# A change to a kernel

A Trainium2 kernel in raw Bass for eight cores. Each change is traced through the code before it is run; then its result is given, and at the end why.

## The inputs

From the reference program:

~~~python
kernel_name = 'mk_seq_preln_d1_jaxref_2048_41bc7e'
def setup_inputs(seed: int = 0):
    np.random.seed(seed)
    _w = jnp.asarray
    def _L0_attn_setup():
        import jax, jax.numpy as jnp
        import numpy as np
        B, S, DIM = (2, 2048, 2048)
        H, HD = (16, 128)
        WIN = 512
        ROPE_BASE = 10000.0
        INIT_STD = 0.02
        def _rope(x, cos, sin):
            x1 = x[..., 0::2]
            x2 = x[..., 1::2]
            c = cos[None, None]
            s = sin[None, None]
            r1 = x1 * c - x2 * s
            r2 = x1 * s + x2 * c
            return jnp.stack([r1, r2], axis=-1).reshape(x.shape)
        key = jax.random.key(seed)
        ks = jax.random.split(key, 5)
        x = jax.random.normal(ks[0], (B, S, DIM), dtype=jnp.float32)
        Wq = jax.random.normal(ks[1], (DIM, DIM), dtype=jnp.float32) * INIT_STD
        Wk = jax.random.normal(ks[2], (DIM, DIM), dtype=jnp.float32) * INIT_STD
        Wv = jax.random.normal(ks[3], (DIM, DIM), dtype=jnp.float32) * INIT_STD
        Wo = jax.random.normal(ks[4], (DIM, DIM), dtype=jnp.float32) * INIT_STD
        return {'x': x, 'Wq': Wq, 'Wk': Wk, 'Wv': Wv, 'Wo': Wo}
    _L0_attn_in = _L0_attn_setup()
    def _L0_ffn_setup():
        import jax, jax.numpy as jnp
        import numpy as np
        key = jax.random.key(seed)
        k1, k2, k3, k4, k5 = jax.random.split(key, 5)
        B, L, H, N = (2, 2048, 2048, 8192)
        x = jax.random.normal(k1, (B, L, H), dtype=jnp.float32)
        W0 = jax.random.normal(k2, (N, H), dtype=jnp.float32) * (1.0 / np.sqrt(H))
        bias0 = jax.random.normal(k3, (N,), dtype=jnp.float32) * 0.02
        W1 = jax.random.normal(k4, (H, N), dtype=jnp.float32) * (1.0 / np.sqrt(N))
        bias1 = jax.random.normal(k5, (H,), dtype=jnp.float32) * 0.02
        return {'x': x, 'W0': W0, 'bias0': bias0, 'W1': W1, 'bias1': bias1}
    _L0_ffn_in = _L0_ffn_setup()
    _d = {
        "L0_attn_x": _L0_attn_in["x"],
        "L0_attn_Wq": _L0_attn_in["Wq"],
        "L0_attn_Wk": _L0_attn_in["Wk"],
        "L0_attn_Wv": _L0_attn_in["Wv"],
        "L0_attn_Wo": _L0_attn_in["Wo"],
        "L0_ffn_W0": _L0_ffn_in["W0"],
        "L0_ffn_bias0": _L0_ffn_in["bias0"],
        "L0_ffn_W1": _L0_ffn_in["W1"],
        "L0_ffn_bias1": _L0_ffn_in["bias1"],
    }
    _x0 = _d["L0_attn_x"]
    _d["L0_attn_x"] = jax.random.normal(jax.random.fold_in(jax.random.key(seed), 1), (2, 8192, 2048), dtype=_x0.dtype)
    del _x0
    return _d
~~~

## The kernel

This version passes the check below. Parts that the changes do not touch are left out, as marked.

~~~python
import numpy as np
import ml_dtypes
from contextlib import ExitStack
import concourse.bass as bass
import concourse.mybir as mybir
from concourse.bass_utils import run_bass_kernel_spmd
F32 = mybir.dt.float32
F16 = mybir.dt.float16
BF16 = mybir.dt.bfloat16
AF = mybir.ActivationFunctionType
OP = mybir.AluOpType
AX = mybir.AxisListType
BF = ml_dtypes.bfloat16
B, S, D, H, HD, WIN = 2, 8192, 2048, 16, 128, 512
TOWN = 2048
CTX = TOWN + WIN
NI = D // 128
NT0 = CTX // 128
DFF = 8192
SCALE = float(HD) ** -0.5
NEGM = -1.0e9
EPS = 1e-5
DMA_SCRATCH = 16384
NPROJ = 224
NWO = 64
NQ = 4 * (NPROJ + NWO)
NSTEP = 256
NGRP = 64
NPAIR = 72
def item(i):
    u, r = divmod(i, 28)
    if r < 4:
        return u, 0, "kkvv"[r], r % 2
    b, r = divmod(r - 4, 6)
    return u, b + 1, "kkqqvv"[r], r % 2
def pair_of(i):
    u, r = divmod(i, 28)
    if r < 4:
        return 9 * u
    b, r = divmod(r - 4, 6)
    return 9 * u + 1 + 2 * b + r // 2
def step(s):
    u, r = divmod(s, 32)
    return u, 1 + r // 8, (r // 4) % 2, r % 4
def table(keys):
    t = {}
    for n, q in keys:
        t.setdefault(q, []).append(n)
    return t
S_KEY = [44 + (7 * s) // 2 + max(0, 16 - s // 4) for s in range(NSTEP)]
T_KEY = [k + 6 for k in S_KEY]
G_KEY = [T_KEY[4 * g + 3] + 2 for g in range(NGRP)]
V_KEY = [k + 4 for k in G_KEY]
PAIR_LAST = [i for i in range(NPROJ) if item(i)[2] != "v" and item(i)[3] == 1]
R_KEY = [4 * i + 10 for i in PAIR_LAST]
NTWO = 12
TR_KEY = ([-20, -15, -10, -5] + [4 * t for t in range(8)]
          + [32, 37, 42, 47, 52, 58, 64, 70])
TR_GAP = [0] * NTWO + [3] * (NT0 - NTWO)
def wq(t):
    return 4 * NPROJ + 16 * t
L2T_ITEM = [max(4 * t + 12, 20 + 2 * t) for t in range(8)]
L2T_KEY = [4 * (NPROJ + w) for w in L2T_ITEM]
T_S = table(enumerate(S_KEY))
T_T = table(enumerate(T_KEY))
T_G = table(enumerate(G_KEY))
T_V = table(enumerate(V_KEY))
T_M = table((s, k + 1) for s, k in enumerate(S_KEY))
T_X = table((s, k + 2) for s, k in enumerate(S_KEY))
T_N = table((s, k + 3) for s, k in enumerate(S_KEY))
T_C = table((s, k + 1) for s, k in enumerate(T_KEY))
T_O = table((g, k + 2) for g, k in enumerate(V_KEY))
T_OST = table((g, k + 3) for g, k in enumerate(V_KEY))
T_EV = table((i, 4 * i + 4) for i in range(NPROJ))
T_SW = table((r, 4 * i + 5) for r, i in enumerate(PAIR_LAST))
T_RM = table(enumerate(R_KEY))
T_RA = table((r, k + 1) for r, k in enumerate(R_KEY))
T_TR = [table((t, k + r * TR_GAP[t]) for t, k in enumerate(TR_KEY))
        for r in range(2)]
T_TE = [table((t, k + (2 if t < NTWO else 1 + 3 * r))
              for t, k in enumerate(TR_KEY)) for r in range(2)]
T_ST = table((t, k - 5) for t, k in enumerate(TR_KEY))
T_NM = table((t, k - 4) for t, k in enumerate(TR_KEY))
T_LN = table((t, k - 3) for t, k in enumerate(TR_KEY))
T_YA = table((w, 4 * (NPROJ + w) + 4) for w in range(NWO))
T_YS = table((w, 4 * (NPROJ + w) + 5) for w in range(NWO))
T_NM2 = table((t, wq(t) + 22) for t in range(16))
T_LN2 = table((t, wq(t) + 23) for t in range(16))
T_YST = table((t, wq(t) + 20) for t in range(16))
T_LST = table((t, wq(t) + 27) for t in range(16))
T_XL = table((t, max(wq(t) - 28, 0 if t == 0 else 4 * NPROJ + 1))
             for t in range(16))
T_LL = table((t, max(wq(t) + 28, L2T_KEY[t] - 12 if t < 2 else
# ... lines 94 to 96 left out
T_TSUM = table([(0, L2T_KEY[7] + 4)])
Q0, Q1 = -26, NQ + 32
F2U = []
def visits(op, group, p0, p1):
    F2U.extend((op, t, p0, p1 - p0) for t in group)
GA, GB = (0, 1, 2, 3), (4, 5, 6, 7)
# ... lines 103 to 109 left out
NPOS = 64
# ... lines 111 to 126 left out
Y_ADD, Y_NEXT = {}, {}
# ... lines 128 to 133 left out
def build_nc():
    nc = bass.Bass("TRN2", target_bir_lowering=False,
                   dynamic_dma_scratch_size=DMA_SCRATCH)
    def dram_in(name, shape, dtype=F32):
        return nc.dram_tensor(name, shape, dtype, kind="ExternalInput").ap()
    def dram_tmp(name, shape, dtype):
        return nc.dram_tensor(name, shape, dtype, kind="Internal").ap()
# ... lines 141 to 156 left out
    y_sp = dram_tmp("y_sp", [TOWN, D], F32)
    l2_sp = dram_tmp("l2_sp", [TOWN, D], F16)
    g_sp = dram_tmp("g_sp", [8 * 128, 32 * 640], F16)
    out = nc.dram_tensor("out", [TOWN, D], F32, kind="ExternalOutput").ap()
    FB = (nc.sbuf_base + 31) // 32 * 32
    def at(name, shape, dt, off):
        return nc.alloc_sbuf_tensor_at(name, shape, dt, offset=FB + off)
# ... lines 164 to 166 left out
    xb = [at(f"xb{j}", [128, D], F32, 106496 + 8192 * j) for j in range(3)]
    kr = [at(f"kr{b}", [128, 1024], F16, 131072 + 2048 * b) for b in range(5)]
    vr = [at(f"vr{b}", [128, 1024], F16, 141312 + 2048 * b) for b in range(5)]
    qr = [at(f"qr{b}", [128, 1024], F16, 151552 + 2048 * b) for b in range(4)]
    ccs = at("ccs", [128, CTX], F16, 159744)
    sss = at("sss", [128, CTX], F16, 164864)
    pb = [at(f"pb{j}", [128, 512], F16, 169984 + 1024 * j) for j in range(4)]
    pt = [at(f"pt{j}", [128, 2048], F16, 174080 + 4096 * j) for j in range(2)]
    ptb = [at(f"ptb{j}", [128, 512], F16, 182272 + 1024 * j) for j in range(2)]
    ost = [at(f"ost{j}", [128, 512], F16, 184320 + 1024 * j) for j in range(4)]
    eb = [at(f"er{j}", [128, 1024], F16, 190464 + 2048 * j) for j in range(3)]
    es = [at(f"es{j}", [128, 1024], F16, 196608 + 2048 * j) for j in range(3)]
    lnb = [at(f"lnb{j}", [128, D], F16, 202752 + 4096 * j) for j in range(2)]
    wo = [at(f"wo{c}", [128, 8192], F16, 16384 * c) for c in range(4)]
    oT = [at("oT0", [128, 8192], F16, 81920), at("oT1", [128, 8192], F16, 114688)]
    yb = [at(f"yb{j}", [128, D], F32, o) for j, o in
          enumerate((98304, 106496, 65536, 73728))]
    xop = [at("xop0", [128, 7 * 4096], F16, 131072),
           at("xop1", [128, 7 * 4096], F16, 0)]
    w0r = [at(f"w0r{j}", [128, 16 * 512], F16, 81920 + 16384 * j)
# ... lines 187 to 205 left out
    idh = at("idh_s", [128, 128], F16, 210944)
# ... lines 207 to 215 left out
    rstdl, nmean, eps_t = sm[:, 8:10], sm[:, 10:12], sm[:, 12:13]
    sums, nmax, rec = sm[:, 16:20], sm[:, 20:24], sm[:, 24:28]
    ctx = ExitStack()
    with ctx:
        pk = ctx.enter_context(nc.psum_tensor("pk", [128, 3072], F32))
        ptr = [ctx.enter_context(nc.psum_tensor(f"ptr{j}", [128, 1024], F16))
               for j in range(2)]
        fs = {n: ctx.enter_context(nc.semaphore(n)) for n in (
            "sCst", "sRec", "sEps", "sTab", "sMsk", "sBn", "sAg", "sRs", "sNm", "sLn", "sTr",
            "sTe0", "sTe1", "sItem", "sEv", "sRm", "sRope", "sS", "sPc",
            "sMax", "sExp", "sNorm", "sT", "sPTc", "sG", "sPV", "sO", "sYe",
            "sL2T", "sXeD", "sXeA", "sXt", "sB0", "sW0S", "sF1P", "sF1E",
            "sF1A", "sGsum", "sGst0", "sGst1", "sAS", "sW1S", "sF2P",
            "sF2E", "sB1L", "sFin")}
        def sems(name, n):
            return [ctx.enter_context(nc.semaphore(f"{name}{j}"))
                    for j in range(n)]
        sX, sXp = sems("sX", 3), sems("sXp", 3)
        sWK, sWV, sWQ = sems("sWK", 2), sems("sWV", 2), sems("sWQ", 2)
        sSw, sOst, sOT, sWo = sems("sSw", 3), sems("sOst", 4), sems("sOT", 2), sems("sWo", 4)
        sXw, sYs, sLs, sLL = sems("sXw", 4), sems("sYs", 4), sems("sLs", 2), sems("sLL", 2)
        sW0L, sW1L, sA = sems("sW0L", 3), sems("sW1L", NW1), sems("sA", 3)
        sY, sOut = sems("sY", 8), sems("sOut", 8)
        def sc_bank(s):
            return pk[:, (s % 2) * 512:(s % 2) * 512 + 512]
        def dg_part(s):
            return pk[:, 1024 + (s % 4) * 128:1024 + (s % 4) * 128 + 128]
        def pj_bank(i):
            c = (3, 5)[i % 2] * 512
            return pk[:, c:c + 512]
        pv_bank = pk[:, 2048:2560]
        def tr_bank(t, r):
            return ptr[1 if r == 1 and t < NTWO else 0]
        def pe_transpose(tn, t, r):
            if r == 0:
# ... lines 251 to 262 left out
            for j in range(8):
                ins = tn.transpose(
                    tr_bank(t, r)[:, j * 128:(j + 1) * 128],
                    lnb[t % 2][:, (8 * r + j) * 128:(8 * r + j + 1) * 128],
                    idh[:])
            ins.then_inc(fs["sTr"], 1)
        def pe_proj(tn, i, q):
            u, b, kind, half = item(i)
            w = wb[u % 2]["kvq".index(kind)]
            if q == 0:
                if i >= 2:
                    tn.wait_ge(fs["sEv"], i - 1)
                if half == 0 and b <= 1:
                    ws = {"k": sWK, "v": sWV, "q": sWQ}[kind]
# ... lines 277 to 298 left out
            if q == 3:
                ins.then_inc(fs["sItem"], 1)
        def pe_wo(tn, w, q):
            t, c = divmod(w, 4)
            b = t // 4
            if q == 0:
                if w < 2:
                    tn.wait_ge(fs["sEv"], NPROJ + w - 1)
                else:
                    tn.wait_ge(fs["sYe"], w - 1)
                if w < 4:
                    tn.wait_ge(sWo[c], 16)
                if w % 16 == 0:
                    tn.wait_ge(sOT[b % 2], 32 * (b // 2 + 1))
            bank = pj_bank(NPROJ + w)
            ins = None
            for h in range(4 * q, 4 * q + 4):
                o = h * 512 + (t % 4) * 128
                ins = tn.matmul(bank, oT[b % 2][:, o:o + 128],
                                wo[c][:, h * 512:(h + 1) * 512],
                                start=(h == 0), stop=(h == 15))
            if q == 3:
                ins.then_inc(fs["sItem"], 1)
        def pe_scores(tn, s):
            u, b, h, qc = step(s)
            r = 9 * u + 2 * b
            if s % 8 == 0:
                tn.wait_ge(fs["sRope"], r + 1)
            if s == 0:
                tn.wait_ge(fs["sMsk"], 5 * 16)
            if s >= 2:
                tn.wait_ge(fs["sExp"], s - 1)
            bank = sc_bank(s)
            q = qr[b - 1][:, h * 512 + qc * 128:h * 512 + (qc + 1) * 128]
            n1 = 512 - 128 * qc
            k0, k1 = h * 512 + qc * 128, h * 512
            if b == 1:
                tn.matmul(bank[:, 0:n1], mrow[:, :],
                          one[:, :].unsqueeze(1).broadcast_to([1, n1 // 32, 32]),
                          start=True, stop=False)
            tn.matmul(bank[:, 0:n1], q, kr[b - 1][:, k0:k0 + n1],
                      start=(b > 1), stop=True)
            if qc > 0:
                tn.matmul(bank[:, n1:512], q, kr[b][:, k1:k1 + 128 * qc],
                          start=True, stop=True)
            if s >= 1:
                tn.wait_ge(fs["sPc"], s)
            tn.matmul(dg_part(s), q, kr[b][:, k0:k0 + 128],
                      start=True, stop=True).then_inc(fs["sS"], 1)
        def pe_ptrans(tn, s):
            tn.wait_ge(fs["sNorm"], s + 1)
            if s >= 1:
                tn.wait_ge(fs["sPTc"], s)
            ins = None
            for j in range(4):
                c = (s % 2) * 512 + j * 128
                ins = tn.transpose(ptr[1][:, c:c + 128],
                                   pb[s % 4][:, j * 128:(j + 1) * 128], idh[:])
            ins.then_inc(fs["sT"], 1)
        def pe_pv(tn, g):
            u, b, h, _ = step(4 * g)
            tn.wait_ge(fs["sG"], 2 * g + 2)
            if g >= 1:
                tn.wait_ge(fs["sO"], g)
            if h == 0:
                tn.wait_ge(fs["sEv"], 28 * u + 6 * b + 4)
            ins = None
            for qc in range(4):
                for j in range(5):
                    kt = qc + j
                    v = vr[b - 1 + kt // 4]
                    c = (kt % 4) * 256 + h * 128
                    if j < 4:
                        p = pt[g % 2][:, qc * 512 + j * 128:
                                      qc * 512 + (j + 1) * 128]
                    else:
                        p = ptb[g % 2][:, qc * 128:(qc + 1) * 128]
                    ins = tn.matmul(pv_bank[:, qc * 128:(qc + 1) * 128],
                                    v[:, c:c + 128], p,
                                    start=(j == 0), stop=(j == 4))
            ins.then_inc(fs["sPV"], 1)
        def act_rstd(sc, n):
            j = n % 2
            sc.wait_ge(fs["sNm"], n + 1)
            sc.activation(rstdl[:, j:j + 1], aggr[:, 2 * j + 1:2 * j + 2],
                          AF.Ln, bias=eps_t).then_inc(fs["sRs"], 1)
            sc.wait_ge(fs["sRs"], 3 * n + 1)
            sc.activation(rstd[:, j:j + 1], rstdl[:, j:j + 1], AF.Exp,
                          scale=-0.5).then_inc(fs["sRs"], 1)
            sc.wait_ge(fs["sRs"], 3 * n + 2)
            sc.activation(nmr[:, j:j + 1], nmean[:, j:j + 1], AF.Identity,
                          scale=rstd[:, j:j + 1]).then_inc(fs["sRs"], 1)
            sc.wait_ge(fs["sRs"], 3 * n + 3)
        def act_norm(sc, t):
            act_rstd(sc, t)
            if t >= 2:
                sc.wait_ge(fs["sTr"], 2 * t - 2)
            sc.activation(lnb[t % 2][:], xb[t % 3][:], AF.Identity,
                          scale=rstd[:, t % 2:t % 2 + 1],
                          bias=nmr[:, t % 2:t % 2 + 1]).then_inc(fs["sLn"], 1)
        def ln1_dst(t, r):
            b, j = divmod(t, 4)
            return ln1T[b][:, :].rearrange("p (k c) -> p k c", k=16)[
                :, 8 * r:8 * r + 8, j * 128:(j + 1) * 128]
        def act_tevac(sc, t):
            sc.wait_ge(fs["sTr"], 2 * t + 2)
            sc.copy(ln1_dst(t, 1), tr_bank(t, 1)[:, :].rearrange(
                "p (k c) -> p k c", k=8)).then_inc(fs["sTe1"], 1)
        def act_item(sc, i):
            u, b, kind, half = item(i)
            sc.wait_ge(fs["sItem"], i + 1)
            if kind == "v":
                if u >= 1:
                    sc.wait_ge(fs["sPV"], 8 * (u - 1) + min(2 * b + 2, 8))
                dst = vr[b][:, half * 512:(half + 1) * 512]
                sc.copy(dst, pj_bank(i)).then_inc(fs["sEv"], 1)
            else:
                r = pair_of(i)
                if r >= 3:
                    sc.wait_ge(fs["sRope"], r - 2)
                dst = eb[r % 3][:, half * 512:(half + 1) * 512]
                sc.activation(dst, pj_bank(i), AF.Copy,
                              scale=SCALE if kind == "q" else 1.0
                              ).then_inc(fs["sEv"], 1)
        def act_exp(sc, s):
            sc.wait_ge(fs["sMax"], s + 1)
            if s >= 4:
                sc.wait_ge(fs["sT"], s - 3)
            j = s % 4
            sc.activation(pb[j][:], sc_bank(s), AF.Exp,
                          bias=nmax[:, j:j + 1], accum_out=sums[:, j:j + 1]
                          ).then_inc(fs["sExp"], 1)
        def act_ptcopy(sc, s):
            g, qc = divmod(s, 4)
            sc.wait_ge(fs["sT"], s + 1)
            if qc == 0 and g >= 2:
                sc.wait_ge(fs["sPV"], g - 1)
            sc.copy(pt[g % 2][:, qc * 512:(qc + 1) * 512],
                    ptr[1][:, (s % 2) * 512:(s % 2) * 512 + 512]
                    ).then_inc(fs["sPTc"], 1)
        def act_out(sc, g):
            sc.wait_ge(fs["sPV"], g + 1)
            if g >= 4:
                sc.wait_ge(sOst[g % 4], 16 * (g // 4))
            sc.copy(ost[g % 4][:], pv_bank).then_inc(fs["sO"], 1)
        def act_norm2(sc, t):
            act_rstd(sc, NT0 + t)
            if t >= 2:
                sc.wait_ge(sLs[t % 2], 16 * (t // 2))
            sc.activation(lnb[t % 2][:], yb[t % 4][:], AF.Identity,
                          scale=rstd[:, t % 2:t % 2 + 1],
                          bias=nmr[:, t % 2:t % 2 + 1]).then_inc(fs["sLn"], 1)
        def dve_stats(v, n, k, src):
            if k == 0 and n >= 2:
                v.wait_ge(fs["sLn"], n - 1)
            c = (n % 2) * 24 + k * 6
            v.bn_stats(stats[:, c:c + 6], src).then_inc(fs["sBn"], 1)
        def dve_chain(v, n):
            j = n % 2
            v.wait_ge(fs["sBn"], 4 * n + 4)
            v.bn_aggr(aggr[:, 2 * j:2 * j + 2], stats[:, 24 * j:24 * j + 24]
                      ).then_inc(fs["sAg"], 1)
            v.wait_ge(fs["sAg"], n + 1)
            v.tensor_scalar(nmean[:, j:j + 1], aggr[:, 2 * j:2 * j + 1],
                            -1.0, None, OP.mult).then_inc(fs["sNm"], 1)
        def dve_tevac(v, t):
            v.wait_ge(fs["sTr"], 2 * t + 1)
            v.tensor_copy(ln1_dst(t, 0), ptr[0][:, :].rearrange(
                "p (k c) -> p k c", k=8)).then_inc(fs["sTe0"], 1)
        def rope_cols(r):
            u, n = divmod(r, 9)
            b = (n + 1) // 2
            return u, b, n > 0 and n % 2 == 0
        def dve_rope_mul(v, r):
            u, b, isq = rope_cols(r)
            v.wait_ge(sSw[r % 3], 32 * (r // 3 + 1))
            if r == 0:
                v.wait_ge(fs["sTab"], 32)
            e = eb[r % 3][:, :].rearrange("p (h c) -> p h c", h=2)
            w = es[r % 3][:, :].rearrange("p (h c) -> p h c", h=2)
            cb = ccs[:, b * 512:(b + 1) * 512].unsqueeze(1).broadcast_to(
                [128, 2, 512])
            sb = sss[:, b * 512:(b + 1) * 512].unsqueeze(1).broadcast_to(
                [128, 2, 512])
            v.tensor_tensor(w, w, sb, OP.mult).then_inc(fs["sRm"], 1)
            v.tensor_tensor(e, e, cb, OP.mult).then_inc(fs["sRm"], 1)
        def dve_rope_add(v, r):
            u, b, isq = rope_cols(r)
            v.wait_ge(fs["sRm"], 2 * r + 2)
            if u >= 1:
                n = 8 * b if isq else min(8 * b + 8, 32)
                v.wait_ge(fs["sS"], 32 * (u - 1) + n)
            dst = qr[b - 1] if isq else kr[b]
            v.tensor_tensor(dst[:], eb[r % 3][:], es[r % 3][:], OP.add
                            ).then_inc(fs["sRope"], 1)
        def dve_merge(v, s):
            v.wait_ge(fs["sS"], s + 1)
            bank = sc_bank(s)
            v.copy_predicated(bank[:, 0:128], pm[:], dg_part(s)
                              ).then_inc(fs["sPc"], 1)
        def dve_max(v, s):
            v.wait_ge(fs["sPc"], s + 1)
            v.tensor_reduce(nmax[:, s % 4:s % 4 + 1], sc_bank(s), AX.X, OP.max,
                            negate=True).then_inc(fs["sMax"], 1)
        def dve_pnorm(v, s):
            j = s % 4
            v.wait_ge(fs["sExp"], s + 1)
            v.reciprocal(rec[:, j:j + 1], sums[:, j:j + 1]
                         ).then_inc(fs["sRec"], 1)
            v.wait_ge(fs["sRec"], s + 1)
            v.tensor_scalar(pb[j][:], pb[j][:], rec[:, j:j + 1], None,
                            OP.mult).then_inc(fs["sNorm"], 1)
        def dve_tri(v, g):
            v.wait_ge(fs["sPTc"], 4 * g + 4)
            src = pt[g % 2][:, :].rearrange("p (q c) -> p q c", q=4)[:, :, 0:128]
            dst = ptb[g % 2][:, :].rearrange("p (q c) -> p q c", q=4)
            le = mle[:, :].unsqueeze(1).broadcast_to([128, 4, 128])
            gt = mgt[:, :].unsqueeze(1).broadcast_to([128, 4, 128])
            v.tensor_tensor(dst, src, le, OP.mult).then_inc(fs["sG"], 1)
            v.wait_ge(fs["sG"], 2 * g + 1)
            v.tensor_tensor(src, src, gt, OP.mult).then_inc(fs["sG"], 1)
        def dve_yadd(v, w):
            t, c = divmod(w, 4)
            v.wait_ge(fs["sItem"], NPROJ + w + 1)
            if c == 0:
                v.wait_ge(sXw[t % 4], 16 * (t // 4 + 1))
            y = yb[t % 4][:, c * 512:(c + 1) * 512]
            v.tensor_tensor(y, y, pj_bank(NPROJ + w), OP.add
                            ).then_inc(fs["sYe"], 1)
        def dve_ystat(v, w):
            t, c = divmod(w, 4)
            v.wait_ge(fs["sYe"], w + 1)
            dve_stats(v, NT0 + t, c, yb[t % 4][:, c * 512:(c + 1) * 512])
        def sp_swap(s, r):
            s.wait_ge(fs["sEv"], PAIR_LAST[r] + 1)
            s.dma_start(es[r % 3][0:64, :], eb[r % 3][64:128, :]
                        ).then_inc(sSw[r % 3], 16)
            s.dma_start(es[r % 3][64:128, :], eb[r % 3][0:64, :]
                        ).then_inc(sSw[r % 3], 16)
        def sp_ostore(s, g):
            u, b, h, _ = step(4 * g)
            s.wait_ge(fs["sO"], g + 1)
            c = (2 * u + h) * 512
            s.dma_start(o_sp[(b - 1) * 128:b * 128, c:c + 512], ost[g % 4][:]
                        ).then_inc(sOst[g % 4], 16)
        def pool_oload(s, b, part):
            g = (48 if part == 0 else 56) + 2 * (b - 1)
            for gg in (g, g + 1):
                s.wait_ge(sOst[gg % 4], 16 * (gg // 4 + 1))
            if part == 0:
                s.wait_ge(fs["sItem"], (196, 224, 240, 256)[b - 1])
            c0, c1 = (0, 14 * 512) if part == 0 else (14 * 512, 8192)
            s.dma_start(oT[(b - 1) % 2][:, c0:c1],
                        o_sp[(b - 1) * 128:b * 128, c0:c1]
                        ).then_inc(sOT[(b - 1) % 2], 16)
        def sp_xload(s, t):
            if t < 4:
                s.wait_ge(fs["sItem"], 196 if t == 0 else 224)
            else:
                s.wait_ge(sYs[t % 4], 16 * (t // 4))
                s.wait_ge(fs["sLn"], NT0 + t - 3)
            s.dma_start(yb[t % 4][:],
                        x_ctx[WIN + t * 128:WIN + (t + 1) * 128, :]
                        ).then_inc(sXw[t % 4], 16)
        def sp_ystore(s, t):
            s.wait_ge(fs["sYe"], 4 * t + 4)
            s.dma_start(y_sp[t * 128:(t + 1) * 128, :], yb[t % 4][:]
                        ).then_inc(sYs[t % 4], 16)
        def sp_l2store(s, t):
            s.wait_ge(fs["sLn"], NT0 + t + 1)
            s.dma_start(l2_sp[t * 128:(t + 1) * 128, :], lnb[t % 2][:]
                        ).then_inc(sLs[t % 2], 16)
        def load_l2(s, t):
            s.wait_ge(sLs[t % 2], 16 * (t // 2 + 1))
            if t < 2:
                s.wait_ge(fs["sRope"], NPAIR)
            else:
                s.wait_ge(fs["sL2T"], 2 * (t - 1))
            s.dma_start(l2b[t % 2][:], l2_sp[t * 128:(t + 1) * 128, :]
                        ).then_inc(sLL[t % 2], 16)
        def bank(u, which):
            c = ((u % 2) * 3 + "XYZ".index(which)) * 512
            return pk[:, c:c + 512]
        def xblk(tp, blk):
            return xop[tp][:, blk * 4096:(blk + 1) * 4096]
        B11, B12, B21, B22, T1, T2, T4 = range(7)
        T3 = B12
        def w0raw(u, kh, nh):
            g = u // 2
            return w0r[g % 3][:, :].rearrange(
                "p (k n) -> p k n", n=512)[
                :, kh * 8:(kh + 1) * 8,
                (u % 2) * 256 + nh * 128:(u % 2) * 256 + (nh + 1) * 128]
        def w0sum(u, i):
            return w0s[u % 2][:, i * 1024:(i + 1) * 1024].rearrange(
                "p (k n) -> p k n", n=128)
        def gblk(u, blk):
            return gst[u % 2][:, :].rearrange(
                "p (i b c) -> p i b c", b=5, c=128)[:, :, blk, :]
# ... lines 598 to 600 left out
        def ablk(u, blk):
            nk = F2U[u][3]
            return aq[u % 3][:, 0:nk * 640].rearrange(
                "p (k b c) -> p k b c", b=5, c=128)[:, :, blk, :]
        def asblk(u, i):
            nk = F2U[u][3]
            return asum[u % 2][i][:, 0:nk * 128].rearrange(
                "p (k c) -> p k c", c=128)
        def alhs(u, blk, k):
            if blk >= S2:
                return asum[u % 2][blk - S2][:, k * 128:(k + 1) * 128]
            c = k * 640 + blk * 128
            return aq[u % 3][:, c:c + 128]
        def w1blk(pos, blk, n=1):
            return w1s[pos % NW1][:, blk * 512:(blk + n) * 512]
        def eacc(t8, i, n=1):
            return ebuf[t8][:, i * 512:(i + n) * 512]
# ... lines 618 to 621 left out
        def load_a(s, u):
            op, t8, p0, nk = F2U[u]
            st = p0 - 32 * op
            s.dma_start(aq[u % 3][:, 0:nk * 640].rearrange(
                "p (m c) -> p m c", c=640),
                gv[t8, :, st:st + nk, :]).then_inc(sA[u % 3], 16)
        def add_y(g, op, t8):
            g.dma_start(
                ebuf[t8][:, 0:2048].rearrange("p (h o) -> p h o", h=2),
                yv[t8 // 4, t8 % 4, :, :, op * 1024:(op + 1) * 1024],
                accum_op=OP.add).then_inc(sY[t8], 16)
        def load_b1(s, op):
            s.dma_start(b1t[:], bias1_r[0:1, op * 1024:(op + 1) * 1024
                                        ].partition_broadcast(128)
                        ).then_inc(fs["sB1L"], 16)
        def store_o(s, op, t8):
            s.wait_ge(fs["sFin"], 3 * (F2_ORD[op, t8] + 1))
            s.dma_start(
                ov[t8 // 4, t8 % 4, :, :, op * 1024:(op + 1) * 1024],
                ebuf[t8][:, 0:2048].rearrange("p (h o) -> p h o", h=2)
            ).then_inc(sOut[t8], 16)
        def load_w1(g, pos):
            g.dma_start(w1blk(pos, 0, 4), w1_l[pos * 128:(pos + 1) * 128, :]
                        ).then_inc(sW1L[pos % NW1], 16)
        def load_w0(g, gi, kq):
            n = gi % 16
            g.dma_start(w0r[gi % 3][:, kq * 4096:(kq + 1) * 4096],
                        w0_l[n * 128:(n + 1) * 128, kq * 4096:(kq + 1) * 4096]
                        ).then_inc(sW0L[gi % 3], 16)
        def l2_transpose(tn, t):
            tn.wait_ge(sLL[t % 2], 16 * (t // 2 + 1))
            for r in range(2):
# ... lines 654 to 656 left out
                for jj in range(8):
                    ic = 8 * r + jj
                    ins = tn.transpose(
                        ptr[r][:, jj * 128:(jj + 1) * 128],
                        l2b[t % 2][:, ic * 128:(ic + 1) * 128],
                        idh[:])
                ins.then_inc(fs["sL2T"], 1)
        def f1_prod(tn, u, which, first, lhs, rhs_blk, last):
            tp = u // 32
            ins = None
            for k in range(8):
                ins = tn.matmul(
                    bank(u, which), lhs[:, k, :],
                    xblk(tp, rhs_blk)[:, k * 512:(k + 1) * 512],
                    start=(first and k == 0), stop=(k == 7),
                    skip_group_check=not first)
            ins.then_inc(fs["sF1P"], 1)
        def f1_unit(tn, u):
            g = u // 2
# ... lines 676 to 679 left out
            if u == 1:
                tn.wait_ge(fs["sYe"], NWO)
                tn.wait_ge(fs["sO"], NGRP)
            if u == 32:
                tn.wait_ge(fs["sXt"], 8)
# ... lines 685 to 700 left out
        def f2_prod(tn, u, which, first, lblk, bblk, last):
            op, t8, p0, nk = F2U[u]
            ins = None
            for k in range(nk):
                ins = tn.matmul(
                    bank(u, which), alhs(u, lblk, k),
                    w1blk(p0 + k, bblk),
                    start=(first and k == 0), stop=(k == nk - 1),
                    skip_group_check=not first)
            ins.then_inc(fs["sF2P"], 1)
        def f2_unit(tn, u):
            op, t8, p0, nk = F2U[u]
# ... lines 713 to 733 left out
            f2_prod(tn, u, "Y", False, S4, B22, True)
        def f1_gelu(sc, u, blk_, src, n):
            sc.activation(gblk(u, blk_),
                          src.rearrange("p (i c) -> p i c", c=128),
                          AF.Gelu, bias=bias0_s[:, n:n + 1]
                          ).then_inc(fs["sF1A"], 1)
        def x_evac_a(sc, t):
            sc.wait_ge(fs["sL2T"], 2 * t + 2)
            sc.copy(x_dst(t, 1), ptr[1][:, :].rearrange(
                "p (k c) -> p k c", k=8)).then_inc(fs["sXeA"], 1)
        def x_dst(t, r):
            tp, tt = divmod(t, 8)
            b = (B11, B12, B21, B22)[2 * r + tt // 4]
            c = (tt % 4) * 128
            return xblk(tp, b).rearrange(
                "p (k s) -> p k s", k=8)[:, :, c:c + 128]
# ... lines 750 to 768 left out
        def f1_gsum(v, u):
            v.wait_ge(fs["sF1A"], 5 * u + 5)
            v.tensor_add(gblk(u, S1), gblk(u, A21), gblk(u, A22)
                         ).then_inc(fs["sGsum"], 1)
            v.tensor_sub(gblk(u, S3), gblk(u, A11), gblk(u, A21)
                         ).then_inc(fs["sGsum"], 1)
        def f2_asum(v, u):
            v.wait_ge(sA[u % 3], 16 * (u // 3 + 1))
            v.tensor_sub(asblk(u, 0), ablk(u, S1), ablk(u, A11)
                         ).then_inc(fs["sAS"], 1)
            v.wait_ge(fs["sAS"], 2 * u + 1)
            v.tensor_sub(asblk(u, 1), ablk(u, A12), asblk(u, 0)
                         ).then_inc(fs["sAS"], 1)
        def x_evac_v(v, t):
            v.wait_ge(fs["sL2T"], 2 * t + 1)
            v.tensor_copy(x_dst(t, 0), ptr[0][:, :].rearrange(
                "p (k c) -> p k c", k=8)).then_inc(fs["sXeD"], 1)
# ... lines 786 to 859 left out
        with nc.Block() as blk:
            @blk.sync
            def _(s):
                s.dma_start(idh[:], idh_in).then_inc(fs["sCst"], 16)
                for t in range(3):
                    s.dma_start(xb[t][:], x_ctx[t * 128:(t + 1) * 128, :]
# ... lines 866 to 869 left out
                s.dma_start(mgt[:], mgt_in).then_inc(fs["sMsk"], 16)
                s.dma_start(mle[:], mle_in).then_inc(fs["sMsk"], 16)
                s.dma_start(mrow[:], mrow_in).then_inc(fs["sMsk"], 16)
                s.dma_start(one[:], one_in).then_inc(fs["sMsk"], 16)
                s.dma_start(bias0_s[:], bias0_t).then_inc(fs["sB0"], 16)
                for q in range(Q0, Q1):
                    for r in T_SW.get(q, ()):
                        sp_swap(s, r)
                    for g in T_OST.get(q, ()):
                        sp_ostore(s, g)
                    for t in T_XL.get(q, ()):
                        sp_xload(s, t)
                    for t in T_YST.get(q, ()):
                        sp_ystore(s, t)
# ... lines 884 to 889 left out
                for u in range(NU1):
                    tp, m = divmod(u, 32)
                    if 10 + u < 16:
                        load_l2(s, 10 + u)
# ... lines 894 to 922 left out
            def _(g):
                def load_w(u, k, sm):
                    for kg in range(4):
                        n = ((u * 3 + "kvq".index(k)) * 4 + kg) * 128
                        g.dma_start(
                            wb[u % 2]["kvq".index(k)][
                                :, kg * 1024:(kg + 1) * 1024],
                            wqkv[n:n + 128, :]).then_inc(sm[u % 2], 16)
                def load_x(t):
                    g.wait_ge(fs["sLn"], t - 2)
                    g.dma_start(xb[t % 3][:], x_ctx[t * 128:(t + 1) * 128, :]
                                ).then_inc(sXp[t % 3], 16)
                load_w(0, "k", sWK)
                load_w(0, "v", sWV)
                for t in range(3, NT0):
                    load_x(t)
                    if t == 5:
                        load_w(0, "q", sWQ)
                g.wait_ge(fs["sLn"], NT0)
                for u in range(1, 8):
                    if u >= 2:
# ... lines 944 to 948 left out
                for c in range(4):
                    g.wait_ge(fs["sItem"], 200 + 6 * c)
                    g.dma_start(wo[c][:], wo_l[c * 128:(c + 1) * 128, :]
                                ).then_inc(sWo[c], 16)
                    if c == 2:
                        pool_oload(g, 1, 1)
# ... lines 955 to 959 left out
                load_w0(g, 0, 1)
                g.wait_ge(fs["sLn"], NT0 + 13)
                g.wait_ge(sYs[0], 64)
                load_w0(g, 1, 0)
                g.wait_ge(fs["sLn"], NT0 + 14)
                g.wait_ge(sYs[1], 64)
                load_w0(g, 1, 1)
# ... lines 967 to 995 left out
            def _(tn):
                for q in range(Q0, NQ):
# ... lines 998 to 1000 left out
                    if 0 <= q < 4 * NPROJ:
                        pe_proj(tn, q // 4, q % 4)
                    elif q >= 4 * NPROJ:
                        pe_wo(tn, q // 4 - NPROJ, q % 4)
                    for s in T_S.get(q, ()):
                        pe_scores(tn, s)
                    for s in T_T.get(q, ()):
                        pe_ptrans(tn, s)
                    for g in T_V.get(q, ()):
                        pe_pv(tn, g)
                    for t in T_L2T.get(q, ()):
                        l2_transpose(tn, t)
                for u in range(NU1):
                    f1_unit(tn, u)
# ... lines 1015 to 1019 left out
            def _(sc):
                sc.wait_ge(fs["sEps"], 1)
                for q in range(Q0, Q1):
                    for t in T_LN.get(q, ()):
                        act_norm(sc, t)
                    for t in T_TE[1].get(q, ()):
                        act_tevac(sc, t)
                    for i in T_EV.get(q, ()):
                        act_item(sc, i)
                    for s in T_X.get(q, ()):
                        act_exp(sc, s)
                    for s in T_C.get(q, ()):
                        act_ptcopy(sc, s)
                    for g in T_O.get(q, ()):
                        act_out(sc, g)
                    for t in T_LN2.get(q, ()):
                        act_norm2(sc, t)
                    for t in T_L2E.get(q, ()):
                        if t == 0:
                            sc.wait_ge(fs["sRope"], NPAIR)
                            sc.wait_ge(fs["sPV"], NGRP)
                        x_evac_a(sc, t)
                sc.wait_ge(fs["sB0"], 16)
                for u in range(NU1):
# ... lines 1044 to 1046 left out
                    sc.wait_ge(fs["sF1P"], 7 * u + 1)
                    sc.copy(ts1[:], bank(u, "X")).then_inc(fs["sF1A"], 1)
                    if 1 <= u <= 8:
                        x_evac_a(sc, 7 + u)
# ... lines 1051 to 1053 left out
                    if u == 1:
                        sc.wait_ge(sLs[0], 16 * 8)
                        sc.wait_ge(sLs[1], 16 * 8)
                    if u >= 2:
                        sc.wait_ge(fs["sGst0" if u % 2 == 0 else "sGst1"],
# ... lines 1059 to 1070 left out
            def _(v):
                v.memset(eps_t, EPS).then_inc(fs["sEps"], 1)
                for q in range(Q0, Q1):
# ... lines 1074 to 1101 left out
                    for t in T_L2E.get(q, ()):
                        if t == 0:
                            v.wait_ge(fs["sPV"], NGRP)
                        x_evac_v(v, t)
                    if q in T_TSUM:
                        for j in range(4):
                            v.wait_ge(sOst[j], 16 * 16)
                        for part in range(4):
                            x_tsum(v, 0, part)
                f1_wsum(v, 0, 0)
                f1_wsum(v, 0, 1)
                v.wait_ge(fs["sItem"], NPROJ + NWO)
                v.wait_ge(fs["sLn"], NT0 + 15)
                v.wait_ge(sYs[2], 64)
                for u in range(NU1):
# ... lines 1117 to 1151 left out
def _host_prep(inputs):
# ... lines 1153 to 1164 left out
    def unit_cols(wt):
        return wt.reshape(4, 4, 128, 8, 256).transpose(3, 0, 2, 1, 4).reshape(
            8, 4, 128, 1024)
    wqkv = np.ascontiguousarray(np.stack(
        [unit_cols(wk.T[:, perm]), unit_cols(wv.T), unit_cols(wq.T[:, perm])],
        axis=1)).reshape(8 * 3 * 4 * 128, 1024)
# ... lines 1171 to 1180 left out
    idh = np.eye(128, dtype=np.float16)
# ... lines 1182 to 1186 left out
    def per_core_inputs(core):
# ... lines 1188 to 1190 left out
        if q == 0:
            xc = np.concatenate(
                [np.zeros((WIN, D), np.float32), x[b, 0:TOWN]], axis=0)
        else:
            xc = x[b, r0: r0 + TOWN + WIN]
        xc = np.ascontiguousarray(xc)
        pos = np.maximum(np.arange(r0, r0 + CTX), 0).astype(np.float32)
        inv = (1.0 / (10000.0 ** (np.arange(0, HD, 2, dtype=np.float32) / HD))
               ).astype(np.float32)
        fr = pos[None, :] * inv[:, None]
        c64 = np.cos(fr).astype(np.float32)
        s64 = np.sin(fr).astype(np.float32)
        cc = np.concatenate([c64, c64], axis=0).astype(np.float16)
        ss = np.concatenate([-s64, s64], axis=0).astype(np.float16)
        mrow = np.full((1, 128), NEGM if q == 0 else 0.0, np.float32).astype(BF)
        return dict(x_ctx=xc, wqkv=wqkv, wo_l=wo_l, w0_l=w0_l, w1_l=w1_l,
                    bias0_t=bias0_t, bias1_r=bias1_r,
                    cc=np.ascontiguousarray(cc), ss=np.ascontiguousarray(ss),
                    mrow=mrow, one=one, idh=idh, mgt=mgt, mle=mle, pm=pm)
    return [per_core_inputs(c) for c in range(8)]
def kernel(**inputs):
    in_maps = _host_prep(inputs)
    nc = build_nc()
    res = run_bass_kernel_spmd(nc, in_maps, core_ids=list(range(8)))
    x = np.asarray(inputs["L0_attn_x"])
    full = np.empty((B, S, D), dtype=np.float32)
    for c in range(8):
        b, q = c // 4, c % 4
        full[b, q * TOWN:(q + 1) * TOWN, :] = res.results[c]["out"]
    return full
~~~

## The check

Each version is built for the chip and then run in the instruction-level simulator with its race detector on. The run must end, and the outputs must be finite and agree with the reference within bounds. A version can fail by a data race, a semaphore race, a deadlock, NaN or inf, wrong values, a read of memory that it has not written, or a refusal by the build. The simulator fills memory that was never written with NaN and refuses most reads of bytes that still belong to an earlier tile.

## Change 1, to the kernel above

~~~diff
--- before.py
+++ after.py
@@ -48,11 +48,11 @@
         t.setdefault(q, []).append(n)
     return t
 S_KEY = [44 + (7 * s) // 2 + max(0, 16 - s // 4) for s in range(NSTEP)]
-T_KEY = [k + 6 for k in S_KEY]
-G_KEY = [T_KEY[4 * g + 3] + 2 for g in range(NGRP)]
-V_KEY = [k + 4 for k in G_KEY]
+T_KEY = [k + 4 for k in S_KEY]
+G_KEY = [T_KEY[4 * g + 3] + 16 for g in range(NGRP)]
+V_KEY = [k + 3 for k in G_KEY]
 PAIR_LAST = [i for i in range(NPROJ) if item(i)[2] != "v" and item(i)[3] == 1]
-R_KEY = [4 * i + 10 for i in PAIR_LAST]
+R_KEY = [4 * i + 7 for i in PAIR_LAST]
 NTWO = 12
 TR_KEY = ([-20, -15, -10, -5] + [4 * t for t in range(8)]
           + [32, 37, 42, 47, 52, 58, 64, 70])
@@ -68,11 +68,9 @@
 T_M = table((s, k + 1) for s, k in enumerate(S_KEY))
 T_X = table((s, k + 2) for s, k in enumerate(S_KEY))
 T_N = table((s, k + 3) for s, k in enumerate(S_KEY))
-T_C = table((s, k + 1) for s, k in enumerate(T_KEY))
 T_O = table((g, k + 2) for g, k in enumerate(V_KEY))
 T_OST = table((g, k + 3) for g, k in enumerate(V_KEY))
 T_EV = table((i, 4 * i + 4) for i in range(NPROJ))
-T_SW = table((r, 4 * i + 5) for r, i in enumerate(PAIR_LAST))
 T_RM = table(enumerate(R_KEY))
 T_RA = table((r, k + 1) for r, k in enumerate(R_KEY))
 T_TR = [table((t, k + r * TR_GAP[t]) for t, k in enumerate(TR_KEY))
@@ -170,13 +168,16 @@
     qr = [at(f"qr{b}", [128, 1024], F16, 151552 + 2048 * b) for b in range(4)]
     ccs = at("ccs", [128, CTX], F16, 159744)
     sss = at("sss", [128, CTX], F16, 164864)
-    pb = [at(f"pb{j}", [128, 512], F16, 169984 + 1024 * j) for j in range(4)]
-    pt = [at(f"pt{j}", [128, 2048], F16, 174080 + 4096 * j) for j in range(2)]
+    pb = [at(f"pb{j}", [128, 512], F16, o) for j, o in enumerate(
+        (169984, 171008, 172032, 173056, 208896, 209920))]
+    pt = [at(f"pt{j}", [128, 2048], F16, o)
+          for j, o in enumerate((174080, 178176, 204800))]
     ptb = [at(f"ptb{j}", [128, 512], F16, 182272 + 1024 * j) for j in range(2)]
     ost = [at(f"ost{j}", [128, 512], F16, 184320 + 1024 * j) for j in range(4)]
     eb = [at(f"er{j}", [128, 1024], F16, 190464 + 2048 * j) for j in range(3)]
     es = [at(f"es{j}", [128, 1024], F16, 196608 + 2048 * j) for j in range(3)]
     lnb = [at(f"lnb{j}", [128, D], F16, 202752 + 4096 * j) for j in range(2)]
+    lna = [at(f"lna{j}", [128, D], F16, 196608 + 4096 * j) for j in range(2)]
     wo = [at(f"wo{c}", [128, 8192], F16, 16384 * c) for c in range(4)]
     oT = [at("oT0", [128, 8192], F16, 81920), at("oT1", [128, 8192], F16, 114688)]
     yb = [at(f"yb{j}", [128, D], F32, o) for j, o in
@@ -223,16 +224,17 @@
         fs = {n: ctx.enter_context(nc.semaphore(n)) for n in (
             "sCst", "sRec", "sEps", "sTab", "sMsk", "sBn", "sAg", "sRs", "sNm", "sLn", "sTr",
             "sTe0", "sTe1", "sItem", "sEv", "sRm", "sRope", "sS", "sPc",
-            "sMax", "sExp", "sNorm", "sT", "sPTc", "sG", "sPV", "sO", "sYe",
+            "sMax", "sExp", "sNorm", "sG", "sPV", "sO", "sYe",
             "sL2T", "sXeD", "sXeA", "sXt", "sB0", "sW0S", "sF1P", "sF1E",
             "sF1A", "sGsum", "sGst0", "sGst1", "sAS", "sW1S", "sF2P",
             "sF2E", "sB1L", "sFin")}
         def sems(name, n):
             return [ctx.enter_context(nc.semaphore(f"{name}{j}"))
                     for j in range(n)]
+        sPT = sems("sPT", 6)
         sX, sXp = sems("sX", 3), sems("sXp", 3)
         sWK, sWV, sWQ = sems("sWK", 2), sems("sWV", 2), sems("sWQ", 2)
-        sSw, sOst, sOT, sWo = sems("sSw", 3), sems("sOst", 4), sems("sOT", 2), sems("sWo", 4)
+        sOst, sOT, sWo = sems("sOst", 4), sems("sOT", 2), sems("sWo", 4)
         sXw, sYs, sLs, sLL = sems("sXw", 4), sems("sYs", 4), sems("sLs", 2), sems("sLL", 2)
         sW0L, sW1L, sA = sems("sW0L", 3), sems("sW1L", NW1), sems("sA", 3)
         sY, sOut = sems("sY", 8), sems("sOut", 8)
@@ -345,16 +347,6 @@
                 tn.wait_ge(fs["sPc"], s)
             tn.matmul(dg_part(s), q, kr[b][:, k0:k0 + 128],
                       start=True, stop=True).then_inc(fs["sS"], 1)
-        def pe_ptrans(tn, s):
-            tn.wait_ge(fs["sNorm"], s + 1)
-            if s >= 1:
-                tn.wait_ge(fs["sPTc"], s)
-            ins = None
-            for j in range(4):
-                c = (s % 2) * 512 + j * 128
-                ins = tn.transpose(ptr[1][:, c:c + 128],
-                                   pb[s % 4][:, j * 128:(j + 1) * 128], idh[:])
-            ins.then_inc(fs["sT"], 1)
         def pe_pv(tn, g):
             u, b, h, _ = step(4 * g)
             tn.wait_ge(fs["sG"], 2 * g + 2)
@@ -369,7 +361,7 @@
                     v = vr[b - 1 + kt // 4]
                     c = (kt % 4) * 256 + h * 128
                     if j < 4:
-                        p = pt[g % 2][:, qc * 512 + j * 128:
+                        p = pt[g % 3][:, qc * 512 + j * 128:
                                       qc * 512 + (j + 1) * 128]
                     else:
                         p = ptb[g % 2][:, qc * 128:(qc + 1) * 128]
@@ -422,30 +414,31 @@
                               ).then_inc(fs["sEv"], 1)
         def act_exp(sc, s):
             sc.wait_ge(fs["sMax"], s + 1)
-            if s >= 4:
-                sc.wait_ge(fs["sT"], s - 3)
+            if s == 4:
+                sc.wait_ge(fs["sTr"], 2 * NT0)
+            if s >= 6:
+                sc.wait_ge(sPT[s % 6], 16 * (s // 6))
             j = s % 4
-            sc.activation(pb[j][:], sc_bank(s), AF.Exp,
+            sc.activation(pb[s % 6][:], sc_bank(s), AF.Exp,
                           bias=nmax[:, j:j + 1], accum_out=sums[:, j:j + 1]
                           ).then_inc(fs["sExp"], 1)
-        def act_ptcopy(sc, s):
-            g, qc = divmod(s, 4)
-            sc.wait_ge(fs["sT"], s + 1)
-            if qc == 0 and g >= 2:
-                sc.wait_ge(fs["sPV"], g - 1)
-            sc.copy(pt[g % 2][:, qc * 512:(qc + 1) * 512],
-                    ptr[1][:, (s % 2) * 512:(s % 2) * 512 + 512]
-                    ).then_inc(fs["sPTc"], 1)
         def act_out(sc, g):
             sc.wait_ge(fs["sPV"], g + 1)
             if g >= 4:
                 sc.wait_ge(sOst[g % 4], 16 * (g // 4))
             sc.copy(ost[g % 4][:], pv_bank).then_inc(fs["sO"], 1)
+        def l2_src(t):
+            return (lna if t < 4 else lnb)[t % 2]
         def act_norm2(sc, t):
             act_rstd(sc, NT0 + t)
             if t >= 2:
                 sc.wait_ge(sLs[t % 2], 16 * (t // 2))
-            sc.activation(lnb[t % 2][:], yb[t % 4][:], AF.Identity,
+            if t == 0:
+                sc.wait_ge(fs["sRope"], NPAIR)
+            if t == 4:
+                sc.wait_ge(fs["sPV"], NGRP)
+                sc.wait_ge(sLs[1], 32)
+            sc.activation(l2_src(t)[:], yb[t % 4][:], AF.Identity,
                           scale=rstd[:, t % 2:t % 2 + 1],
                           bias=nmr[:, t % 2:t % 2 + 1]).then_inc(fs["sLn"], 1)
         def dve_stats(v, n, k, src):
@@ -471,7 +464,7 @@
             return u, b, n > 0 and n % 2 == 0
         def dve_rope_mul(v, r):
             u, b, isq = rope_cols(r)
-            v.wait_ge(sSw[r % 3], 32 * (r // 3 + 1))
+            v.wait_ge(fs["sEv"], PAIR_LAST[r] + 1)
             if r == 0:
                 v.wait_ge(fs["sTab"], 32)
             e = eb[r % 3][:, :].rearrange("p (h c) -> p h c", h=2)
@@ -480,11 +473,14 @@
                 [128, 2, 512])
             sb = sss[:, b * 512:(b + 1) * 512].unsqueeze(1).broadcast_to(
                 [128, 2, 512])
-            v.tensor_tensor(w, w, sb, OP.mult).then_inc(fs["sRm"], 1)
+            v.tensor_tensor(w[0:64], e[64:128], sb[64:128], OP.mult
+                            ).then_inc(fs["sRm"], 1)
+            v.tensor_tensor(w[64:128], e[0:64], sb[0:64], OP.mult
+                            ).then_inc(fs["sRm"], 1)
             v.tensor_tensor(e, e, cb, OP.mult).then_inc(fs["sRm"], 1)
         def dve_rope_add(v, r):
             u, b, isq = rope_cols(r)
-            v.wait_ge(fs["sRm"], 2 * r + 2)
+            v.wait_ge(fs["sRm"], 3 * r + 3)
             if u >= 1:
                 n = 8 * b if isq else min(8 * b + 8, 32)
                 v.wait_ge(fs["sS"], 32 * (u - 1) + n)
@@ -506,11 +502,13 @@
             v.reciprocal(rec[:, j:j + 1], sums[:, j:j + 1]
                          ).then_inc(fs["sRec"], 1)
             v.wait_ge(fs["sRec"], s + 1)
-            v.tensor_scalar(pb[j][:], pb[j][:], rec[:, j:j + 1], None,
+            v.tensor_scalar(pb[s % 6][:], pb[s % 6][:], rec[:, j:j + 1], None,
                             OP.mult).then_inc(fs["sNorm"], 1)
         def dve_tri(v, g):
-            v.wait_ge(fs["sPTc"], 4 * g + 4)
-            src = pt[g % 2][:, :].rearrange("p (q c) -> p q c", q=4)[:, :, 0:128]
+            for qc in range(4):
+                s = 4 * g + qc
+                v.wait_ge(sPT[s % 6], 16 * (s // 6 + 1))
+            src = pt[g % 3][:, :].rearrange("p (q c) -> p q c", q=4)[:, :, 0:128]
             dst = ptb[g % 2][:, :].rearrange("p (q c) -> p q c", q=4)
             le = mle[:, :].unsqueeze(1).broadcast_to([128, 4, 128])
             gt = mgt[:, :].unsqueeze(1).broadcast_to([128, 4, 128])
@@ -529,12 +527,17 @@
             t, c = divmod(w, 4)
             v.wait_ge(fs["sYe"], w + 1)
             dve_stats(v, NT0 + t, c, yb[t % 4][:, c * 512:(c + 1) * 512])
-        def sp_swap(s, r):
-            s.wait_ge(fs["sEv"], PAIR_LAST[r] + 1)
-            s.dma_start(es[r % 3][0:64, :], eb[r % 3][64:128, :]
-                        ).then_inc(sSw[r % 3], 16)
-            s.dma_start(es[r % 3][64:128, :], eb[r % 3][0:64, :]
-                        ).then_inc(sSw[r % 3], 16)
+        def sp_ptrans(sp, s):
+            g, qc = divmod(s, 4)
+            sp.wait_ge(fs["sNorm"], s + 1)
+            if s == 8:
+                sp.wait_ge(fs["sTr"], 2 * NT0)
+            if qc == 0 and g >= 3:
+                sp.wait_ge(fs["sPV"], g - 2)
+            sp.dma_start_transpose(
+                pt[g % 3][:, qc * 512:(qc + 1) * 512].rearrange(
+                    "p (j c) -> p j c", j=4),
+                pb[s % 6][:]).then_inc(sPT[s % 6], 16)
         def sp_ostore(s, g):
             u, b, h, _ = step(4 * g)
             s.wait_ge(fs["sO"], g + 1)
@@ -566,7 +569,7 @@
                         ).then_inc(sYs[t % 4], 16)
         def sp_l2store(s, t):
             s.wait_ge(fs["sLn"], NT0 + t + 1)
-            s.dma_start(l2_sp[t * 128:(t + 1) * 128, :], lnb[t % 2][:]
+            s.dma_start(l2_sp[t * 128:(t + 1) * 128, :], l2_src(t)[:]
                         ).then_inc(sLs[t % 2], 16)
         def load_l2(s, t):
             s.wait_ge(sLs[t % 2], 16 * (t // 2 + 1))
@@ -873,8 +876,8 @@
                 s.dma_start(one[:], one_in).then_inc(fs["sMsk"], 16)
                 s.dma_start(bias0_s[:], bias0_t).then_inc(fs["sB0"], 16)
                 for q in range(Q0, Q1):
-                    for r in T_SW.get(q, ()):
-                        sp_swap(s, r)
+                    for st in T_T.get(q, ()):
+                        sp_ptrans(s, st)
                     for g in T_OST.get(q, ()):
                         sp_ostore(s, g)
                     for t in T_XL.get(q, ()):
@@ -1004,8 +1007,6 @@
                         pe_wo(tn, q // 4 - NPROJ, q % 4)
                     for s in T_S.get(q, ()):
                         pe_scores(tn, s)
-                    for s in T_T.get(q, ()):
-                        pe_ptrans(tn, s)
                     for g in T_V.get(q, ()):
                         pe_pv(tn, g)
                     for t in T_L2T.get(q, ()):
@@ -1028,8 +1029,6 @@
                         act_item(sc, i)
                     for s in T_X.get(q, ()):
                         act_exp(sc, s)
-                    for s in T_C.get(q, ()):
-                        act_ptcopy(sc, s)
                     for g in T_O.get(q, ()):
                         act_out(sc, g)
                     for t in T_LN2.get(q, ()):
@@ -1201,7 +1200,7 @@
         c64 = np.cos(fr).astype(np.float32)
         s64 = np.sin(fr).astype(np.float32)
         cc = np.concatenate([c64, c64], axis=0).astype(np.float16)
-        ss = np.concatenate([-s64, s64], axis=0).astype(np.float16)
+        ss = np.concatenate([s64, -s64], axis=0).astype(np.float16)
         mrow = np.full((1, 128), NEGM if q == 0 else 0.0, np.float32).astype(BF)
         return dict(x_ctx=xc, wqkv=wqkv, wo_l=wo_l, w0_l=w0_l, w1_l=w1_l,
                     bias0_t=bias0_t, bias1_r=bias1_r,
~~~

### Trace

1. Diff, hunk by hunk.
 - Keys: `T_KEY` becomes S+4, `G_KEY` T+16, `V_KEY` G+3, `R_KEY` 4i+7. `T_C` and `T_SW` go.
 - Buffers: `pb` has 6 slots, the new ones at 208896 and 209920. `pt` has 3, the new one at 204800. `lna` sits at 196608 and 200704.
 - Semaphores: sT, sPTc and sSw go; six sPT come.
 - `pe_ptrans` and `act_ptcopy` become `sp_ptrans`, a DMA transpose.
 - `act_exp`, `dve_pnorm`, `dve_tri` and `pe_pv` are re-indexed.
 - `act_norm2` and `sp_l2store` use `l2_src`, with waits at t=0 and t=4.
 - The rope swap becomes two cross-half multiplies, sRm counts 3 per pair, and the halves of `ss` are exchanged.

2. Addresses. lnb0 is 202752–206848 and lnb1 206848–210944. `pt[2]` is 204800–208896, over both. `pb[4]` and `pb[5]` are 208896–210944, inside lnb1, and `idh` starts at 210944. lnb is last read by PE transposes, sTr 40. `if s == 4: sc.wait_ge(fs["sTr"], 2 * NT0)` precedes the first `pb[4]` write, and s=5 follows on ACT. `pt[2]` is first written at g=2, s=8, behind the same wait on SP. Key check: exp(4) is at 44+14+15+2=75, and the last transpose is at 70+3=73. No cycle there.

3. pb reuse. exp(6) waits `sPT[0]` ≥ 16, exp(255) waits `sPT[3]` ≥ 16·42. Transpose s+6 follows norm(s+6), which follows exp(s+6), which waited for transpose s in full. Increments of each sPT are therefore ordered, and 16k identifies one transfer. This meets the Trainium skill's DMA page on one semaphore per in-flight slot. `dve_tri` may see a larger value, which still implies its own transfer landed.

4. pt reuse. Transposes of g≥3 wait sPV ≥ g-2, so pv(g-3), the previous reader of `pt[g % 3]`, is complete. qc 1 to 3 follow on SP.

5. ptb still has two slots, and the old copy's wait for sPV ≥ g-1 is gone. Can tri(g) overwrite `ptb[g % 2]` under pv(g-2)? act_out(g-2), which waits sPV ≥ g-1, has key S[4g-5]+25. exp(4g+3) has key S[4g+3]+2, which is S[4g-5]+30, or +28 while the extra term shrinks. ACT thus waits for pv(g-2) before issuing exp(4g+3), and sExp leads through pnorm on DVE to tri(g). The order survives.

6. sums, nmax and rec remain four-deep while pb is six-deep. exp(s) overwrites the sums of s-4: reciprocal(s-4) is followed on DVE by its sRec wait, and max(s) comes later (S[s]+1 or after, against S[s-4]+3), so sMax carries the order. nmax: max(s) follows the sExp wait of pnorm(s-4). rec: reciprocal(s) writes what tensor_scalar(s-4) read. That is a later write after an earlier read on the same DVE queue, with many waits and instructions between, but no direct sNorm wait. The Vector page's measured hazard is read-after-write; this one is write-after-read on a FIFO engine.

7. Rope values. Old: low half e[64:128]·(-s), high half e[0:64]·s. New table is [s, -s]: w[0:64] = e[64:128]·sb[64:128] = e_hi·(-s), and w[64:128] = e[0:64]·s. Same numbers. Both SBUF inputs of each multiply start in one quadrant, so the hang rule on the Trainium skill's VectorE page is not met. es is fully written before the add.

8. Rope ordering. sRm reaches 3r+3 after three multiplies, as the add waits. The third, `v.tensor_tensor(e, e, cb, OP.mult)`, writes e after two reads by the preceding multiplies with no wait. Is this a race? It is write-after-read on one FIFO engine; the earlier instructions consume e first. `dve_tri` does guard a similar pair with sG, so some doubt remains about the detector's rule, which the Trainium skill does not say. es[r%3] reuse is ordered: mul(r+3) needs sEv, which needs sRope ≥ r+1.

9. Transposing DMA. Source `pb[s % 6]` is [128,512] F16; destination is [128,4,128] in SBUF. dtype is 2 bytes, partitions are a multiple of 16, the engine is SP, and offsets are 32-byte multiples on an aligned FB. Block j holds in[c, 128j+p], the old layout. All transposes issue from SP, so the crossbar's two-stream corruption does not arise.

10. Deadlock by keys.
 - V_KEY[g] is S[4g+3]+23. v items of u=1: b=0 at 124 needs pv(1) at 106; b=3 at 196 needs pv(7) at 184.
 - Rope add u=1, b=3 at 188 needs score 31 at 161.
 - Last pv: 936+4+16+3=959, out 961, store 962. `pe_wo(0)` at 896 needs stores of g=56 and 57, the latter at 878.
 - norm2(0) at 919 needs the last rope at 892; norm2(4) at 983 needs sPV 64 at 959.
 - Transposes at T[4g] need pv(g-3), about 12 keys earlier.
 No backward edge appears.

11. lna. lna0 covers es0 and es1, lna1 covers es2 and 202752–204800 of lnb0, clear of `pt[2]`. The t=0 wait `sRope ≥ NPAIR` frees es. At t=4, lnb0 overlaps lna1 and `pt[2]`: sPV 64 and `sLs[1]` ≥ 32 free them, and the ordinary `sLs[0]` ≥ 32 covers t=2. lnb1 at t=5 follows on ACT. The address of l2b is left out; its sRope wait suggests the eb/es area, and 188416–196608 would fit exactly below lna, but nothing is claimed.

12. xop0 covers pb, pt and ptb; `x_evac_a` and `x_evac_v` wait sPV 64, after all transposes. ptr[1] now serves only early and l2 transposes. Five semaphores leave and six come. Whether a removed name survives in left-out lines of l2_transpose or pe_transpose cannot be seen.

13. Forecast: every removed cross-engine wait has a replacement. The riskiest new access is tri(g) writing ptb, closed by `sc.wait_ge(fs["sPV"], g + 1)` in `act_out` ahead of exp(4g+3). The remaining doubt is the unguarded same-engine rewrite of e and rec. The version is expected to pass.

Verdict before the run: it passes the check (chance of passing: 69 in 100).

### Result

The version failed with a data race.

~~~text
RaceCondition: Single-core race (core 0)
WRITE(er0_88) without proper synchronization with prior op READ(er0_88) which is DVE instruction #61, but this WRITE is only synchronized with DVE instructions through #54.
Prior Instruction I-22699 : DVE TensorTensor out=[dt.float16@es0_91_set:[[1024, 64], [1, 1024]]] in=[dt.float16@er0_88_set+65536:[[1024, 64], [1, 1024]], dt.float16@sss_72_set+163840:[[2560, 64], [0, 2], [1, 512]]] op=AluOpType.mult  update:S[sRm]++1
Current Instruction I-22701 : DVE TensorTensor out=[dt.float16@er0_88_set:[[1024, 128], [1, 1024]]] in=[dt.float16@er0_88_set:[[1024, 128], [1, 1024]], dt.float16@ccs_71_set:[[2560, 128], [0, 2], [1, 512]]] op=AluOpType.mult  update:S[sRm]++1
~~~

## Trying a fix

The prior line is the first multiply of `dve_rope_mul`: it reads `e[64:128]` (er0 + 65536) into `w[0:64]` as DVE #61. The current line is the third, which rewrites all of er0; its last observed DVE completion is #54. Step 8 weighed this pair and trusted queue order, which the check does not accept for a write after a read. Before the change, `w` held a DMA copy, so no multiply read `e` ahead of its rewrite. The change made both half multiplies read it. sRm rises by 3 per pair, so both reads are complete at 3r+2; the third multiply must wait for that. For `rec`, reciprocal(s) waits sExp, exp(s) waits sMax, and max(s) follows tensor_scalar(s-4) on DVE, so nothing is missing there.

~~~diff
--- before.py
+++ after.py
@@ -478,4 +478,5 @@
             v.tensor_tensor(w[64:128], e[0:64], sb[0:64], OP.mult
                             ).then_inc(fs["sRm"], 1)
+            v.wait_ge(fs["sRm"], 3 * r + 2)
             v.tensor_tensor(e, e, cb, OP.mult).then_inc(fs["sRm"], 1)
         def dve_rope_add(v, r):
~~~

Earlier pairs leave sRm at 3r, and the two half multiplies, issued before the wait, raise it to 3r+2. The wait therefore covers both reads and cannot block forever; the add still waits for 3r+3. es reuse stays ordered through sRope and sEv. What remains is a fault hidden behind this early one, in the transposing DMA's layout or in the shared lna, lnb, pb and pt bytes near left-out buffers. None is found in the printed lines. Chance of passing: 84 in 100.

The patched version passed the check.

The run confirms that waiting for both half multiplies before `e` is rewritten satisfies the check, and the check found no other fault behind the race; the version was not run on a chip. The patch cures the reported fault and keeps every part of the change. No other printed place needs the same wait.

## Why change 1 failed

The rule that decides is the detector's, as the message shows it: DVE queue order does not order a write after an earlier read. In the passing kernel the swap DMAs read `eb`, and `v.wait_ge(sSw[r % 3], 32 * (r // 3 + 1))` covered both. On the chip, the VectorE page's model holds the third multiply, whose output starts in quadrant 0 after one in quadrant 2. By that model only the checker objects, and the added wait gives an order that the chip already keeps at this place.

The trace in hindsight. Step 8 reached the exact place and asked "Is this a race?", then answered "the earlier instructions consume e first", taking queue order as enough for the checker. The printed code spoke against that: `dve_tri` places `v.wait_ge(fs["sG"], 2 * g + 1)` between reading `src` and rewriting it, with no data passing between the two. Step 8 noticed that wait and left it as doubt.

Step 13's "every removed cross-engine wait has a replacement" is false: sSw also protected the rewrite of `e`, and the new sEv wait stands before the half multiplies, so it cannot cover their reads of `e`.

Step 12's "xop0 covers pb, pt and ptb" is false for the new slots: xop0 ends at 131072 + 57344 = 188416, while `pt[2]`, `pb[4]` and `pb[5]` lie at 204800 and above. This has no part in the failure.

Step 6's doubt about `rec` could have been closed from its own key comparison, since the order that sMax and sExp carry also covers `tensor_scalar` of step s-4. The patched version keeps those lines. The recounted keys of step 10 hold.

To carry over. When a Vector instruction rewrites bytes that an earlier Vector instruction read through a different view, as here where DMA readers became Vector reads of the halves of `e`, check that a wait or an explicit drain before the rewrite implies, directly or through another engine, that the read has finished, because this detector does not accept DVE queue order for such a write-after-read.
